# A change to a kernel

A Trainium2 kernel in raw Bass for eight cores. Each change is traced through the code before it is run; then its result is given, and at the end why.

## The inputs

From the reference program:

~~~python
kernel_name = 'mk_hybrid_d1_jaxref_r4_8e6346'
~~~

The reference program's inputs, by name, type and shape, before any split over the cores:

~~~text
L0_attn_a_x: float32 [16, 512, 256]
L0_attn_a_time_maa_x: float32 [1, 1, 256]
L0_attn_a_time_maa_w: float32 [1, 1, 256]
L0_attn_a_time_maa_k: float32 [1, 1, 256]
L0_attn_a_time_maa_v: float32 [1, 1, 256]
L0_attn_a_time_maa_r: float32 [1, 1, 256]
L0_attn_a_maa_w1: float32 [256, 128]
L0_attn_a_maa_w2: float32 [4, 32, 256]
L0_attn_a_decay_w1: float32 [256, 64]
L0_attn_a_decay_w2: float32 [64, 256]
L0_attn_a_time_decay: float32 [1, 1, 256]
L0_attn_a_time_faaaa: float32 [1, 16, 1, 1, 16]
L0_attn_a_Wr: float32 [256, 256]
L0_attn_a_Wk: float32 [256, 256]
L0_attn_a_Wv: float32 [256, 256]
L0_attn_a_Wo: float32 [256, 256]
L0_attn_a_ln_g: float32 [256]
L0_attn_a_ln_b: float32 [256]
L0_attn_b_Wq: float32 [256, 256]
L0_attn_b_Wk: float32 [256, 256]
L0_attn_b_Wv: float32 [256, 256]
L0_attn_b_Wb: float32 [256, 8]
L0_attn_b_ln_w: float32 [256]
L0_attn_b_ln_b: float32 [256]
L0_ffn_router_weight: float32 [16, 256]
L0_ffn_e_bias: float32 [16]
L0_ffn_gate_w: float32 [16, 128, 256]
L0_ffn_up_w: float32 [16, 128, 256]
L0_ffn_down_w: float32 [16, 256, 128]
L0_ffn_sh_gate_w: float32 [256, 256]
L0_ffn_sh_up_w: float32 [256, 256]
L0_ffn_sh_down_w: float32 [256, 256]
~~~

## The kernel

This version passes the check below. Parts that the changes do not touch are left out, as marked.

~~~python
import concourse.bass as bass
from concourse import mybir
from contextlib import ExitStack
CORES, ROWS, T, C = 8, 2, 512, 256
P = 128
NT = T // P
NH = C // P
E, EH = 16, 128
NS = 2
NE = NS + E
SLOTS = 4
RH, RN, RQ = 16, 16, 64
# ... lines 13 to 25 left out
SCHEDULE_1 = """
    norm_x.0 decay_weights mix_in.0 rates_first.0 mix_first.0 squares.0 mix.0.0 mix.0.1 use.0.0 mix.0.2
# ... lines 28 to 106 left out
class Ring:
    def __init__(self, sem, tag, banks, names):
        self.banks, self.turn = banks, {name: n for n, name in enumerate(names)}
        self.filled = sem(f"{tag}_filled")
        self.emptied = [sem(f"{tag}{i}_emptied") for i in range(3)]
# ... lines 112 to 132 left out
def hybrid_layers(nc, x, maa, maa_w1, maa_w2, decay_w1, decay_w2, time_decay, u_col, w_rkvo, ln_a,
# ... lines 134 to 139 left out
    with ctx:
        def sb(name, shape, dt=f32, stack=ctx):
            return stack.enter_context(nc.sbuf_tensor(name, shape, dt))
# ... lines 143 to 186 left out
        class Norms:
            def __init__(self, sem, names):
                self.turn = {name: n + 1 for n, name in enumerate(names)}
                self.var, self.rstd = sem("norm_var"), sem("norm_rstd")
                self.done = [sem(f"normed{row}") for row in range(ROWS)]
# ... lines 192 to 212 left out
        class Ffn:
# ... lines 214 to 216 left out
            def __init__(self, sem, stack, tag, runs, big, first_waits=(), before_route={}, early={}, silu=False):
                self.runs, self.first_waits, self.before_route = runs, first_waits, before_route
                self.s = sem.group("ffn", " ".join(self.PER_RUN))
# ... lines 220 to 320 left out
            def act_route(self, act, k):
                self.wait(act, "lg", k, 1)
                act.activation(self.sc[:, :], CBK[:, 0:NT * E], ACT.Tanh, scale=0.5 / XS).then_inc(self.s["th"], 1)
# ... lines 324 to 326 left out
            def act_gate(self, act, k, e, a):
# ... lines 328 to 336 left out
                else:
                    act.activation(self.th[:, :], GB[:, :], ACT.Tanh, scale=FG[:, e:e + 1]).then_inc(self.s["tanh"], 1)
# ... lines 339 to 400 left out
                if a < NH - 1:
                    if e > 0:
                        self.lo_step(dve, False, k, e - 1)
                    return
                if self.silu:
                    return
                self.wait(dve, "tanh", k, e + 1)
                dve.scalar_tensor_tensor(self.th[:, :], self.th[:, :], 1.0, GB[:, :], ALU.add, ALU.mult)\
                   .then_inc(self.s["gd"], 1)
            def dve_up(self, dve, k, e, a):
                th = self.th[:, :]
                if a < NH - 1:
                    if e >= NS:
                        r = e - NS
                        self.wait(dve, self.gated, k, e + 1)
                        self.wait(dve, f"spread{r % SLOTS}", k, 16 * (r // SLOTS + 1))
                        dve.tensor_tensor(th, th, self.spread[r % SLOTS], ALU.mult).then_inc(self.s["wd"], 1)
                    return
                if e < NS:
                    self.wait(dve, self.gated, k, e + 1)
                else:
                    self.wait(dve, "wd", k, e - NS + 1)
                self.wait(dve, "u", k, e + 1)
                if e >= 1 or k > 0:
                    self.wait(dve, "lo", k, e)
                dve.scalar_tensor_tensor(self.h[:, :], UBK[:, :], self.up_factor[:, e:e + 1], th, ALU.mult, ALU.mult).then_inc(self.s["h"], 1)
            def dve_out(self, dve, k):
                xr = X[self.runs[k][0]]
                for n, bank in enumerate((YA, YB)):
                    self.wait(dve, *(("ya", k, 1), ("dn", k, NE))[n])
                    dve.scalar_tensor_tensor(xr[:, 2 * n:2 * n + 2, :], bank[:, :].rearrange("p (t c) -> p t c", c=C),
                                             FO[:, :], xr[:, 2 * n:2 * n + 2, :], ALU.mult, ALU.add).then_inc(self.s["res"], 1)
            def on_vector(self, dve, link):
                return {"ffn_turn": lambda k: self.dve_turn(dve, k),
                        "rank_groups": lambda k: self.dve_rank_groups(dve, link, k),
                        "rank_experts": lambda k: self.dve_rank_experts(dve, link, k),
                        "weigh": lambda k: self.dve_weigh(dve, link, k),
                        "g": lambda k, e, a: self.dve_gate(dve, k, e, a),
                        "u": lambda k, e, a: self.dve_up(dve, k, e, a),
                        "d": lambda k, e, part: self.lo_step(dve, False, k, e) if (e, part) == (NE - 1, 0) else None,
                        "ffn_out": lambda k: self.dve_out(dve, k)}
        with ExitStack() as stack:
            sem = Sems(stack)
            def t(name, shape, dt=f32):
                return sb(name, shape, dt, stack)
            MAA = t("MAA", [P, 5, NH])
            W1, W2 = t("W1", [P, NH, P]), t("W2", [P, C])
            DW1, DWM = t("DW1", [P, NH, 64]), t("DWM", [P, RH])
            UC, UB = t("UC", [P, NH]), t("UB", [P, NH, P])
            WR = t("WR", [P, 4, NH, C])
            LNA = t("LNA", [P, 2, NH])
            GD32, U32 = t("gate_down32", [P, NE * C]), t("up32", [P, NE * C])
            G32, U32v = (w[:, :].rearrange("p (a n) -> p a n", a=NH) for w in (GD32, U32))
            D32 = GD32[:, :].rearrange("p (e n) -> p e n", e=NE)
            wd = WD[:, :, :, :].rearrange("p s e n -> p (s e n)")
            SQ = wd.bitcast(f32).rearrange("p (a n) -> p a n", a=NH)
            SQ16 = wd.bitcast(bf16).rearrange("p (m a n) -> p m a n", m=2, a=NH)
            ONE = t("one", [P, 1], bf16)
            WARM = t("warm", [P, 2])
            N2, RN_, NM = (t(n, [P, 2 * NE]) for n in ("norm2", "rnorm", "norm"))
            MX, MB = t("mx", [2 * NE, 1]), t("mb", [2 * NE, P])
            MS, RS, NN, RR = (t(n, [P, 2 * NE]) for n in ("ms", "rs", "nn", "rr"))
            DM, DX, DSQ, DR = (t(n, [P, 1]) for n in ("dm", "dx", "dsq", "dr"))
            DM2 = t("dm2", [P, NH])
            DXB = t("dxb", [1, P])
            XT, XX = t("xt", [P, NH, T + 1]), t("xx", [P, NH, T])
            TM, DT = t("tm", [P, T]), t("dt", [P, T])
            XF = t("xf", [P, 2, NH, T])
            u32_parts = [U32[:, n * NH * T:(n + 1) * NH * T] for n in range(3)]
            KK, VV = ([t(n, [P, NT, C])[:, :, :], u32_parts[m].rearrange("p (t c) -> p t c", c=C)]
                      for m, n in enumerate(("k", "v")))
            RT = [t("rT", [P, NH, T])[:, :, :], u32_parts[2].rearrange("p (a t) -> p a t", a=NH)]
            WE, DEC, WS = ([t(f"{n}{row}", shape) for row in range(ROWS)] for n, shape in (
                ("we", [P, NT * RH]), ("dec", [P, 2, NT * RH]), ("ws", [P, NH, NT, 2])))
            WX = [N[row][:, :, :].rearrange("p t c -> p (t c)") for row in range(ROWS)]
            KT, PR = t("kT", [P, NH, T]), t("rk", [P, NH, T])
            RX = t("rx", [P, NH, 8, P])
            WM, EW = t("wm", [P, 2, 512]), t("ew", [P, 2, 2, 512])
            KWP = t("kwp", [P, 2, C])
            S = t("s", [P, 2, NH, P])
# ... lines 481 to 487 stand in the diff
            w = sem.group("w", "sq norm root pow turn max rs scaled hi lo dn dsq most dpow dscaled dhi done")
            R = [sem.group(f"r{row}", "xx mixin mixed wx dec prod rx0 rx1 wm used kw s yv yr yn")
                 for row in range(ROWS)]
            norms = Norms(sem, [("x", *s[1:]) if s[0] == "norm_x" else ("y", *s[1:]) for s in ORDER_1
                                if s[0] in ("norm_x", "project_y")])
            def fills(step):
                name, n = step[0], step[1:]
                return {"mix_in": [("x", *n, 0), ("x", *n, 1)], "mix_first": [("m", *n)],
                        "mix": [("mix", *n, 0), ("mix", *n, 1)],
                        "use": [(n[0], fill) for fill in (("dt",), ("k0", "k1"), ("v0", "v1"), ("r0", "r1"))[n[-1] % 4]] if n else [],
                        "decay_rates": [("w", *n)], "decays": [("dec", *n)], "prep": [("kT", *n, 0), ("kT", *n, 1)],
                        "args": [("arg", *n, 0), ("arg", *n, 1)], "scores": [("score", *n, 0), ("score", *n, 1)],
                        "intra": [("diag", *n), ("kv", *n)], "inter": [("y", *n)],
                        "turn_y": [("yT", *n)], "project_y": [("o", *n)]}.get(name) or []
            def fills_of(on_second):
                return [name for s in ORDER_1 for name in fills(s) if on_second_ring(s) == on_second]
            def on_second_ring(step):
                return step[1] == 1 and step[0] in ("mix_in", "mix_first", "mix", "use", "decay_rates", "decays")
            first, second = Ring(sem, "ring", banks[5:], fills_of(False)), Ring(sem, "ffn_ring", banks[:3], fills_of(True))
            def early(row):
                return second if row == 1 else first
            late = first
            ffn = Ffn(sem, stack, "fa", [(0, (norms.done[0], 1 + NT), True)],
                      big=(GD32[:, 0:1024].rearrange("p (a t) -> p a t", a=NH),
                           GD32[:, 1024:2048].bitcast(f16).rearrange("p (s a t) -> p s a t", s=2, a=NH),
                           GD32[:, 2048:3072].bitcast(f16).rearrange("p (b s t) -> p b s t", b=2, s=2),
                           GD32[:, 3072:3584], GD32[:, 3584:4096],
                           [GD32[:, 4096:4608]] + [U32[:, 3072 + n * T:3584 + n * T] for n in range(3)]),
                      first_waits=((w["lo"], 4 * NH), (w["done"], 2), (ld_route, 2 * 16)),
                      before_route={0: lambda pe: second.wait_empty(pe)})
            with nc.Block() as block:
                @block.sync
                def _(sp):
                    sp.dma_start(X[0][:, :, :], x_rows[0]).then_inc(x_in[0], 16)
                    sp.dma_start(CC32[:, :], c32).then_inc(ld_consts, 16)
                    for dst, src in ((MAA[:, :, :], maa.rearrange("p (f a) -> p f a", a=NH)),
                                     (W1[:, :, :], maa_w1.rearrange("(a p) n -> p a n", p=P)),
                                     (W2[:, :], maa_w2.rearrange("f k n -> (f k) n")),
                                     (DW1[:, :, :], decay_w1.rearrange("(a p) n -> p a n", p=P)),
                                     (DW2, decay_w2), (TD, time_decay.unsqueeze(0)), (UC[:, :], u_col)):
                        sp.dma_start(dst, src).then_inc(ld_mix, 16)
                    for dst, src in ((WR[:, :, :, :], w_rkvo.rearrange("f (a p) n -> p f a n", p=P)),
# ... lines 530 to 535 stand in the diff
                    sp.dma_start(WRT[:, :, :], router.rearrange("(a p) n -> p a n", p=P)).then_inc(ld_route, 16)
                    sp.dma_start(EB[:, :], e_bias.unsqueeze(0).to_broadcast([P, E])).then_inc(ld_route, 16)
                    sp.wait_ge(w["hi"], NH)
                    sp.wait_ge(w["lo"], 2 * NH)
                    sp.dma_start(D32, down.rearrange("e p n -> p e n")).then_inc(w_in[2], 16)
                    follow(ORDER_1, ffn.on_sync(sp))
                @block.tensor
                def _(pe):
                    def norms_sum(m):
                        pe.wait_ge(p_zero, 1)
                        pe.wait_ge(w["sq"], NH * (m + 1))
                        for e in range(NE):
                            for a in range(NH):
                                last = pe.matmul(YA[:, m * NE + e:m * NE + e + 1], SQ16[:, m, a, e * EH:e * EH + EH],
                                                 ONE[:, :], start=a == 0, stop=a == NH - 1)
                        last.then_inc(w["norm"], 1)
                    def norms_turn():
                        pe.wait_ge(ld_consts, 16)
                        pe.wait_ge(w["turn"], 1)
                        pe.transpose(YA[0:2 * NE, P:2 * P], NM[:, :], ident[:, :]).then_inc(w["norm"], 1)
                    def norms_max():
                        pe.wait_ge(w["max"], 1)
                        pe.matmul(YA[:, 2 * P:2 * P + 2 * NE], MB[:, :], ident[0:2 * NE, 0:2 * NE], start=True, stop=True)\
                          .then_inc(w["norm"], 1)
                    def down_turn():
                        pe.wait_ge(w["turn"], 2)
                        pe.transpose(YB[0:1, 0:P], DM[:, :], ident[:, :]).then_inc(w["norm"], 1)
                    def down_max():
                        pe.wait_ge(w["max"], 2)
                        pe.matmul(YB[:, P:P + 1], DXB[:, :], ident[0:1, 0:1], start=True, stop=True).then_inc(w["norm"], 1)
                    def mix_in(row):
                        pe.wait_ge(ld_consts, 16)
                        pe.wait_ge(norms.done[row], 1)
                        for a in range(NH):
                            b = early(row).take(pe, ("x", row, a))
                            for i in range(NT):
                                last = pe.transpose(b[:, i * P:i * P + P], N[row][:, i, a * P:a * P + P], ident[:, :])
                            last.then_inc(early(row).filled, 1)
                    def mix_first(row):
                        b = early(row).take(pe, ("m", row))
                        pe.wait_ge(ld_mix, 7 * 16)
                        for a in range(NH):
                            pe.wait_ge(R[row]["mixin"], a + 1)
                            last = pe.matmul(b[:, :], W1[:, a, :], XF[:, 1, a, :], start=a == 0, stop=a == NH - 1)
                        last.then_inc(early(row).filled, 1)
                    def mix(row, f):
                        early(row).released(pe, ("m", row))
                        part = slice(32 * f, 32 * f + 32)
                        for a in range(NH):
                            pe.matmul(early(row).take(pe, ("mix", row, f, a))[:, :], W2[part, a * P:a * P + P], TM[part, :],
                                      start=True, stop=True, tile_position=(32 * f, 0)).then_inc(early(row).filled, 1)
                    def use(row, f):
                        pe.wait_ge(R[row]["mixed"], f + 1)
                        pe.wait_ge(ld_proj, 3 * 16)
                        ring, xf = early(row), XF[:, f % 2, :, :]
                        if f == 0:
                            b = ring.take(pe, (row, "dt"))
                            for a in range(NH):
                                last = pe.matmul(b[0:64, :], DW1[:, a, :], xf[:, a, :], start=a == 0, stop=a == NH - 1)
                            last.then_inc(ring.filled, 1)
                        elif f < 3:
                            for n in range(2):
                                b = ring.take(pe, (row, f"{'_kv'[f]}{n}"))
                                for j in range(2):
                                    i = 2 * n + j
                                    for a in range(NH):
                                        last = pe.matmul(b[:, j * C:j * C + C], xf[:, a, i * P:i * P + P],
                                                         WR[:, f, a, :], start=a == 0, stop=a == NH - 1)
                                last.then_inc(ring.filled, 1)
                        else:
                            for n in range(NH):
                                b = ring.take(pe, (row, f"r{n}"))
                                for a in range(NH):
                                    last = pe.matmul(b[:, :], WR[:, 0, a, n * P:n * P + P], xf[:, a, :],
                                                     start=a == 0, stop=a == NH - 1)
                                last.then_inc(ring.filled, 1)
                    def decay_rates(row):
                        b = early(row).take(pe, ("w", row))
                        pe.wait_ge(d_weights, 1)
                        early(row).released(pe, (row, "dt"))
# ... lines 616 to 665 left out
                    def intra(row, i):
                        b = late.take(pe, ("diag", row, i))
                        pe.wait_ge(d_weights, 1)
# ... lines 669 to 714 left out
                def _(act):
# ... lines 716 to 729 left out
                        act.wait_ge(w["dn"], 2)
                        act.activation(SQ[:, :, :].rearrange("p a n -> p (a n)"), GD32[:, :], ACT.Square).then_inc(w["dsq"], 1)
                    def down_parts(n):
                        half = slice(NE // 2 * n, NE // 2 * (n + 1))
                        act.wait_ge(w["dscaled"], 1)
                        act.copy(WD[:, 0, half, :], D32[:, half, :]).then_inc(w["dhi"], 1)
                    def mix_in(row):
                        if row == 1:
                            act.wait_ge(R[0]["mixed"], 4)
                        for a in range(NH):
                            b = early(row).wait_fill(act, ("x", row, a))
                            act.copy(XT[:, a, 1:T + 1], b[:, :]).then_inc(early(row).empty(("x", row, a)), 1)
                    def mix_first(row):
                        b = early(row).wait_fill(act, ("m", row))
                        act.activation(TM[:, :], b[:, :], ACT.Tanh).then_inc(early(row).empty(("m", row)), 1)
                    def use(row, f):
                        ring = early(row)
                        if f == 0:
                            b = ring.wait_fill(act, (row, "dt"))
                            if row == 0:
                                act.wait_ge(d_weights, 1)
                            act.activation(DT[0:64, :], b[0:64, :], ACT.Tanh).then_inc(ring.empty((row, "dt")), 1)
                            return
                        if row == 1 and f == 1:
                            act.wait_ge(w["lo"], 4 * NH)
                        for n in range(2):
                            name = (row, f"{'_kvr'[f]}{n}")
                            b = ring.wait_fill(act, name)
                            if f < 3:
                                dst = (None, KK, VV)[f][row][:, 2 * n:2 * n + 2, :]
                                act.copy(dst, b[:, :].rearrange("p (t c) -> p t c", c=C)).then_inc(ring.empty(name), 1)
                            else:
                                act.copy(RT[row][:, n, :], b[:, :]).then_inc(ring.empty(name), 1)
                    def decay_rates(row):
                        b = early(row).wait_fill(act, ("w", row))
                        act.activation(WE[row][:, :], b[:, 0:NT * RH], ACT.Exp).then_inc(early(row).empty(("w", row)), 1)
                    def decays(row):
                        b = early(row).wait_fill(act, ("dec", row))
                        act.activation(DEC[row][:, :, :], b[:, 0:128].rearrange("p (a n) -> p a n", a=2), ACT.Exp)\
                           .then_inc(R[row]["dec"], 1)
                        act.activation(WS[row][:, :, :, :].rearrange("p a t c -> p (a t c)"), b[:, 128:144], ACT.Exp)\
                           .then_inc(early(row).empty(("dec", row)), 1)
                    def prep(row):
                        for a in range(NH):
                            b = late.wait_fill(act, ("kT", row, a))
                            if row == 1:
                                act.wait_ge(R[0]["prod"], 1)
                            act.copy(KT[:, a, :], b[:, :]).then_inc(late.empty(("kT", row, a)), 1)
                    def args(row, i):
                        for n in range(2):
                            b = late.wait_fill(act, ("arg", row, i, n))
                            if i >= 2:
                                act.wait_ge(R[row]["used"], i - 1)
                            elif row == 1:
                                act.wait_ge(R[0]["used"], NT - 1 + i)
                            act.activation(EW[:, i % 2, n, :], b[:, :], ACT.Exp).then_inc(late.empty(("arg", row, i, n)), 1)
                    def spread(row, i):
                        if i >= 1:
                            late.wait_fill(act, ("score", row, i - 1, 1))
                        elif row == 1:
                            late.wait_fill(act, ("score", 0, NT - 1, 1))
                        for h in range(8):
                            last = act.activation(RX[:, 1, h, :], RT[row][:, 1, i * P:i * P + P], ACT.Copy,
                                                  scale=K32["heads8"][:, h:h + 1])
                        last.then_inc(R[row]["rx1"], 1)
                    def spread_first(row):
                        act.wait_ge(ld_consts, 16)
                        for n in range(2):
                            early(row).released(act, (row, f"r{n}"))
                        spread(row, 0)
                    def spread_next(row, i):
                        spread(row, i + 1)
                    def turn_y(row, i):
                        b = late.wait_fill(act, ("yT", row, i))
                        for a in range(NH):
                            last = act.activation(YT[:, a * P:a * P + P], b[:, a * P:a * P + P], ACT.Identity,
                                                  bias=LNA[:, 1, a:a + 1], scale=LNA[:, 0, a:a + 1])
                        last.then_inc(late.empty(("yT", row, i)), 1)
                    stages = dict(squares=squares, high=high, down_square=down_square, down_parts=down_parts,
                                  mix_in=mix_in, mix_first=mix_first, use=use, decay_rates=decay_rates, decays=decays,
# ... lines 810 to 816 stand in the diff
                    link = linker(dve, d_chain)
                    def norms_root():
                        dve.wait_ge(w["norm"], 2)
                        dve.tensor_scalar(N2[:, :], YA[:, 0:2 * NE], TINY, None, ALU.max).then_inc(w["root"], 1)
                        dve.wait_ge(w["root"], 1)
                    def norms_turn():
                        dve.wait_ge(w["pow"], 1)
                        dve.tensor_tensor(NM[:, :], N2[:, :], RN_[:, :], ALU.mult).then_inc(w["turn"], 1)
                        dve.wait_ge(w["turn"], 1)
                        dve.tensor_tensor(NN[:, 0:NE], NM[:, 0:NE], NM[:, NE:], ALU.mult)
                        link(dve.tensor_tensor(RR[:, 0:NE], RN_[:, 0:NE], RN_[:, NE:], ALU.mult))
                    def norms_max():
                        dve.wait_ge(w["norm"], 3)
                        link(dve.tensor_reduce(MX[:, :], YA[0:2 * NE, P:2 * P], AX.X, ALU.max))
                        dve.tensor_copy(MB[:, :], MX[:, :].to_broadcast([2 * NE, P])).then_inc(w["max"], 1)
                    def factors():
                        dve.wait_ge(w["norm"], 4)
                        link(dve.tensor_scalar(MS[:, :], YA[:, 2 * P:2 * P + 2 * NE], 1.0 / FULL, None, ALU.mult))
                        link(dve.reciprocal(RS[:, :], MS[:, :]))
                        dve.tensor_scalar(FG[:, :], MS[:, 0:NE], 0.5 / XS, None, ALU.mult)
                        dve.tensor_scalar(FS[:, :], MS[:, 0:NE], 1.0 / XS, None, ALU.mult)
                        link(dve.tensor_tensor(FU[:, :], MS[:, NE:], RR[:, 0:NE], ALU.mult))
                        link(dve.tensor_scalar(FU[:, :], FU[:, :], HS / XS, None, ALU.mult))
                        link(dve.tensor_tensor(FH[:, :], MS[:, 0:NE], MS[:, NE:], ALU.mult))
                        link(dve.tensor_tensor(FH[:, :], FH[:, :], RR[:, 0:NE], ALU.mult))
                        dve.tensor_scalar(FH[:, :], FH[:, :], 0.5 * HS / (XS * XS), None, ALU.mult).then_inc(w["rs"], 1)
                    def down_norms(n):
                        half = slice(NE // 2 * n, NE // 2 * (n + 1))
                        dve.wait_ge(w_in[2], 16)
                        dve.tensor_tensor(D32[:, half, :], D32[:, half, :],
                                          NN[:, half].unsqueeze(2).to_broadcast([P, NE // 2, C]), ALU.mult).then_inc(w["dn"], 1)
                    def down_most(a):
                        dve.wait_ge(w["dsq"], 1)
                        dve.tensor_reduce(DM2[:, a:a + 1], SQ[:, a, :], AX.X, ALU.max).then_inc(w["most"], 1)
                    def down_turn():
                        dve.wait_ge(w["most"], NH)
                        dve.tensor_reduce(DM[:, :], DM2[:, :], AX.X, ALU.max).then_inc(w["turn"], 1)
                    def down_max():
                        dve.wait_ge(w["norm"], 5)
                        link(dve.tensor_reduce(DX[0:1, :], YB[0:1, 0:P], AX.X, ALU.max))
                        link(dve.tensor_scalar(DX[0:1, :], DX[0:1, :], TINY, None, ALU.max))
                        dve.tensor_copy(DXB[:, :], DX[0:1, :].to_broadcast([1, P])).then_inc(w["max"], 1)
                    def down_root():
                        dve.wait_ge(w["norm"], 6)
                        dve.tensor_copy(DSQ[:, :], YB[:, P:P + 1]).then_inc(w["root"], 1)
                    def down_scale():
                        dve.wait_ge(w["dpow"], 1)
                        link(dve.tensor_scalar(DR[:, :], DR[:, :], FULL, None, ALU.mult))
                        dve.tensor_scalar(D32, D32, DR[:, :], None, ALU.mult).then_inc(w["dscaled"], 1)
                        link(dve.reciprocal(FO[:, :], DR[:, :]))
                        dve.tensor_scalar(FO[:, :], FO[:, :], 1.0 / HS, None, ALU.mult)
                    def down_parts(n):
                        half = slice(NE // 2 * n, NE // 2 * (n + 1))
                        dve.wait_ge(w["dhi"], n + 1)
                        dve.tensor_tensor(WD[:, 1, half, :], D32[:, half, :], WD[:, 0, half, :], ALU.subtract).then_inc(w["done"], 1)
                    def decay_weights():
                        dve.wait_ge(ld_consts, 16)
                        dve.wait_ge(ld_mix, 7 * 16)
                        dve.wait_ge(p_zero, 1)
                        dve.memset(XT[:, :, 0:1], 0.0)
                        dve.memset(DT[64:128, :], 1.0)
                        link(dve.tensor_reduce(DWM[0:64, :], DW2.rearrange("p (h n) -> p h n", n=RN), AX.X, ALU.add))
                        link(dve.tensor_reduce(DWM[64:65, :], TD.rearrange("p (h n) -> p h n", n=RN), AX.X, ALU.add))
                        dve.tensor_scalar(DWM[0:64, :], DWM[0:64, :], 1.0 / RN, None, ALU.mult)
                        dve.tensor_scalar(DWM[64:65, :], DWM[64:65, :], 1.0 / RN, None, ALU.mult)
                        for a in range(NH):
                            last = dve.tensor_scalar(UB[:, a, :], K32["same16"][:, :], UC[:, a:a + 1], None, ALU.mult)
                        last.then_inc(d_weights, 1)
                    def norm_x(row):
                        dve.wait_ge(x_in[row], 16)
                        norms.moments(dve, link, row, (0, NT))
                        norms.standardise(dve, row, (0, NT), ("x", row))
                    def mix_in(row):
                        if row == 1:
                            dve.wait_ge(R[0]["mixed"], 4)
                            first.wait_fill(dve, (0, "r1"))
                        dve.wait_ge(ld_mix, 7 * 16)
                        for a in range(NH):
                            early(row).released(dve, ("x", row, a))
                            dve.tensor_tensor(XX[:, a, :], XT[:, a, 0:T], XT[:, a, 1:T + 1], ALU.subtract)\
# ... lines 897 to 982 left out
                    stages = dict(norms_root=norms_root, norms_turn=norms_turn, norms_max=norms_max,
                                  factors=factors, down_norms=down_norms, down_most=down_most, down_turn=down_turn,
                                  down_max=down_max, down_root=down_root, down_scale=down_scale, down_parts=down_parts,
                                  decay_weights=decay_weights, norm_x=norm_x, mix_in=mix_in, mix=mix,
# ... lines 987 to 990 left out
                def _(pool):
# ... lines 992 to 1075 left out
                    pool.memset(WARM[:, :], 0.0).then_inc(warm, 1)
                    pool.memset(ONE[:, :], 1.0)
                    pool.memset(KWP[:, :, :], 0.0)
                    pool.memset(DWM[:, :], 0.0).then_inc(p_zero, 1)
                    pool.wait_ge(p_zero, 1)
# ... lines 1081 to 1085 left out
            sem.end()
        with ExitStack() as stack:
            sem = Sems(stack)
# ... lines 1089 to 1110 left out
            d_chain, vp_zero, warm2 = sem("dve_chain"), sem("values_cleared"), sem("warm_tile2")
            WARM2 = t("warm2", [P, 2])
            ld_delta, ld_eye, stored = sem("delta_loaded"), sem("eye_loaded"), sem("outputs_stored")
            D = [sem.group(f"d{row}", "zero kb vbb ov orr kc sq ss rn kh turn exp a st0 st1 mat inv tst mul "
                                      "tz tld ks vs up s o os") for row in range(ROWS)]
            norms = Norms(sem, [("x", s[1]) if s[0] == "norm_x2" else ("y", s[1], s[2]) for s in ORDER_2
# ... lines 1117 to 1126 left out
            first, second = Ring(sem, "ring", banks[5:], fills_of(False)), Ring(sem, "ffn_ring", banks[:3], fills_of(True))
# ... lines 1128 to 1131 left out
            ffn = Ffn(sem, stack, "fb", [(1, None, True), (0, (norms.done[0], 1 + NT), True), (1, (norms.done[1], 1 + NT), True)],
# ... lines 1133 to 1139 left out
            with nc.Block() as block:
# ... lines 1141 to 1295 left out
                def _(act):
# ... lines 1297 to 1300 left out
                    def project(row, i):
# ... lines 1302 to 1308 left out
                        act.activation(SG[:, i % 2, 0:C], b[:, C:2 * C], ACT.Tanh, scale=0.5)
                        b = early(row).wait_fill(act, ("qb", row, i))
                        act.activation(SG[:, i % 2, C:C + DH], b[:, C:C + DH], ACT.Tanh, scale=0.5)
# ... lines 1312 to 1357 left out
                def _(dve):
                    link = linker(dve, d_chain)
# ... lines 1360 to 1508 left out
            sem.end()
# ... lines 1510 to 1576 left out
~~~

## The check

Each version is built for the chip and then run in the instruction-level simulator with its race detector on. The run must end, and the outputs must be finite and agree with the reference within bounds. A version can fail by a data race, a semaphore race, a deadlock, NaN or inf, wrong values, a read of memory that it has not written, or a refusal by the build. The simulator fills memory that was never written with NaN and refuses most reads of bytes that still belong to an earlier tile. The race detector takes semaphore waits and drains, with what follows from them, as order. Queue order serves between TensorE's matmuls and transposes, except in the row-tile case below; on another engine it does not order a compute instruction's write after an earlier compute instruction's read, whatever the distance. It also counts as data races, when nothing orders them, two engines on one PSUM bank and 32-partition quadrant, reads included; two matmuls from different row tiles of one tiling mode into one bank and quadrant; and two Pool instructions in which different Q7 cores both read or both write the same 16 partitions, the cores being counted from each operand's start partition. A wait on an engine's compute instruction covers its earlier compute instructions. Most reads of SBUF or PSUM bytes last written under another tensor's name are refused, padding included.

## Change 1, to the kernel above

~~~diff
--- before.py
+++ after.py
@@ -481,7 +481,7 @@
             SM, Y, YN, YT, DV = t("sm", [P, NH, P]), t("y", [P, C]), t("yn", [P, C]), t("yT", [P, C]), t("dv", [P, C])
             ystats, ymv, yve = (t(n, [P, NT, k]) for n, k in (("yst", 6), ("ymv", 2), ("yve", 2)))
             DW2, TD = YN[0:64, :], YT[0:1, :]
-            d_chain, p_zero, d_weights, warm = sem("dve_chain"), sem("pool_cleared"), sem("decay_weights"), sem("warm_tile")
+            d_chain, p_zero, d_weights, warm, tables = (sem(n) for n in ("dve_chain", "pool_cleared", "decay_weights", "warm_tile", "tables_loaded"))
             ld_consts, ld_mix, ld_proj, ld_route = (sem("loaded_" + n) for n in ("consts", "mix", "projections", "router"))
             x_in = [sem(f"x{row}_loaded") for row in range(ROWS)]
             w_in = [sem(n) for n in ("gate_loaded", "up_loaded", "down_loaded")]
@@ -530,6 +530,7 @@
                                      (LNA[:, :, :], ln_a.rearrange("p (f a) -> p f a", a=NH)),
                                      (CC16[:, :], c16)):
                         sp.dma_start(dst, src).then_inc(ld_proj, 16)
+                    sp.wait_ge(tables, 1)
                     sp.dma_start(G32, gate.rearrange("(a p) n -> p a n", p=P)).then_inc(w_in[0], 16)
                     sp.dma_start(U32v, up.rearrange("(a p) n -> p a n", p=P)).then_inc(w_in[1], 16)
                     sp.dma_start(X[1][:, :, :], x_rows[1]).then_inc(x_in[1], 16)
@@ -810,7 +811,7 @@
                                   prep=prep, args=args, spread_first=spread_first, spread_next=spread_next, turn_y=turn_y)
                     act.wait_ge(ld_proj, 3 * 16)
                     act.wait_ge(warm, 1)
-                    act.activation(WARM[:, 1:2], WARM[:, 0:1], ACT.Tanh)
+                    act.activation(WARM[:, 1:2], WARM[:, 0:1], ACT.Tanh).then_inc(tables, 1)
                     follow(ORDER_1, ffn.on_scalar(act), stages)
                 @block.vector
                 def _(dve):
~~~

### Trace

1. Hunks in order.
 - Hunk 1: the four-name unpack becomes a five-name unpack from a generator, adding semaphore `tables` ("tables_loaded").
 - Hunk 2: the sync queue gets `sp.wait_ge(tables, 1)` between the `ld_proj` loads and the loads of `G32`, `U32v`, `X[1]`, `WRT`, `EB`.
 - Hunk 3: the warm-up Tanh on `WARM` gets `.then_inc(tables, 1)`.
 - No buffer, bank, shape or index changes.

2. Hunk 1, the names. The left side has `d_chain, p_zero, d_weights, warm, tables`, five; the tuple has "dve_chain", "pool_cleared", "decay_weights", "warm_tile", "tables_loaded", five in the same order. The generator is consumed at once, while `sem` is the `Sems` of the first stack. The earlier four keep their meanings.

3. Does one more semaphore exceed the supply? The Trainium skill gives 256 per NeuronCore. The printed first-phase groups are 17 for `w`, 14 names times two rows (28) for `R`, 4 in `Norms` and 4 in each of two rings (8). The single names are 5 in the changed line, 4 loads, 2 in `x_in` and 3 in `w_in`. That makes 71, and the `ffn` group's list is left out. The second phase has its own stack, with about 30 names for each of two rows in `D`. The printed part is below the 256 on the core, of which some are reserved, so one more likely has room as far as the lines show.

4. Hunk 2, can the sync wait be met? Before it the queue issues `X[0]` (`x_in[0]` 16), `CC32` (`ld_consts` 16), seven `ld_mix` loads (112) and three `ld_proj` loads (48). None of these issues sits behind a printed wait. So `ld_proj` can reach 48 without passing the new wait.

5. The producer side. ScalarE's printed order is `act.wait_ge(ld_proj, 3 * 16)`, `act.wait_ge(warm, 1)`, the Tanh, then `follow(ORDER_1, ...)`. The waits inside `mix_in`, `use`, `down_parts` and the others are in stage bodies that `follow` calls later. The three `ld_proj` loads give 48, so the first wait passes. The increment is on the activation itself, so it fires on completion.

6. Does `warm` depend on a load now held back? The line is `pool.memset(WARM[:, :], 0.0).then_inc(warm, 1)`. Pool lines 992 to 1075 stand before it and are left out; whether any is more than a definition is not shown. The memset reads no input, and the next printed lines memset `ONE`, `KWP` and `DWM` for `p_zero`. As printed, the chain is Pool memset, `warm` 1, Tanh, `tables` 1, sync continues. No edge in it comes from `w_in`, `x_in[1]` or `ld_route`, so no cycle appears.

7. Could a consumer of a held load block ScalarE before the Tanh? VectorE's `norm_x` for row 1 waits `x_in[1]`, the squares need `w_in`, and the FFN's first waits include `ld_route` at 32. Those engines may stall until the loads land. ScalarE's Tanh needs none of their results, so each stall ends. Sync's later waits, `w["hi"]` at `NH` and `w["lo"]` at `2 * NH`, come after the loads that feed them, as before.

8. Does the later issue open a data race? The held DMAs keep their destinations and semaphores `w_in[0]`, `w_in[1]`, `x_in[1]`, `ld_route`. A reader of `GD32` or `U32` waiting on those counts still waits for landing. Could an early writer now come before the load into the same bytes? `KK[1]`, `VV[1]`, `RT[1]` lie in `U32`, and `use` for row 1 at f == 1 waits `w["lo"]` at `4 * NH`, the splitting of the loaded weights; that count follows `w_in`. The added wait only adds order before these loads.

9. Semaphore race on `tables`: one increment of 1, one wait for 1, no second producer printed. The increment of 1 is a compute increment, which the rules allow. Its value is left to `sem.end()`, as for the other single semaphores; that body is left out.

10. Operand check: the Tanh still reads `WARM[:, 0:1]`, written under that name by Pool and ordered by `warm`, and writes `WARM[:, 1:2]`. Adding an increment changes no operand, and no arithmetic changes.

11. Weighing: the riskiest new access is the sync wait, which could close a cycle with the loads behind it. It is closed by the `ld_proj` loads standing ahead of it and the Tanh standing ahead of `follow`. The remaining doubt is Pool's unseen lines before the `WARM` memset. The forecast is a pass, with loads starting later.

Verdict before the run: it passes the check (chance of passing: 95 in 100).

### Result

The version passed the check.

## Why change 1 passed

A near version deadlocked:

~~~text
DeadlockException: Deadlock detected!
simulate(): machine quiescent with 25 timeline(s) still parked — deadlock:
  core 0 I-118: parked on SemWait { wait: SyncWait { sync_type: semaphore, id: 132, ant_name: Some("r0_mixin"), wait_mode: sem_ge_imm, wait_value: Some(1), wait_reg: None }, receive_overhead_ns: 29 }
  core 0 I-1574: parked on SemWait { wait: SyncWait { sync_type: semaphore, id: 107, ant_name: Some("loaded_projections"), wait_mode: sem_ge_imm, wait_value: Some(48), wait_reg: None }, receive_overhead_ns: 4 }
[cut]
~~~

From that version to this one:

~~~diff
--- before.py
+++ after.py
@@ -527,9 +527,9 @@
                                      (DW2, decay_w2), (TD, time_decay.unsqueeze(0)), (UC[:, :], u_col)):
                         sp.dma_start(dst, src).then_inc(ld_mix, 16)
-                    sp.wait_ge(tables, 1)
                     for dst, src in ((WR[:, :, :, :], w_rkvo.rearrange("f (a p) n -> p f a n", p=P)),
                                      (LNA[:, :, :], ln_a.rearrange("p (f a) -> p f a", a=NH)),
                                      (CC16[:, :], c16)):
                         sp.dma_start(dst, src).then_inc(ld_proj, 16)
+                    sp.wait_ge(tables, 1)
                     sp.dma_start(G32, gate.rearrange("(a p) n -> p a n", p=P)).then_inc(w_in[0], 16)
                     sp.dma_start(U32v, up.rearrange("(a p) n -> p a n", p=P)).then_inc(w_in[1], 16)
~~~

The place that could break is the pair of waits facing each other. `sp.wait_ge(tables, 1)` needs the ScalarE Tanh, and that Tanh stands behind `act.wait_ge(ld_proj, 3 * 16)`, which needs the three `ld_proj` loads from the same sync queue. A queue takes its instructions in order, so a load behind the wait cannot be issued before the wait ends.

This version issues the `WR`, `LNA` and `CC16` loads first. They give 48 on `ld_proj`, ScalarE passes, `warm` reaches 1 from the Pool memset, the Tanh raises `tables`, and sync goes on to `G32`. None of those steps needs a load held behind the wait.

In the near version the wait stood before the `ld_proj` loop. Then sync waited for `tables`, ScalarE waited for `ld_proj`, and neither could move. The message shows core 0 I-1574 parked on "loaded_projections" at 48, which by the code is likely the ScalarE wait before the Tanh, although use() on TensorE waits for the same count. I-118, parked on "r0_mixin" at 1, is likely TensorE in mix_first, downstream of the stall. The sync entry is not in the part of the message printed.

The deciding rule comes from the code: the loads that satisfy a wait must be issued before any wait on their own queue that depends on it.

On a chip. No chip run of this version is shown, and a pass in the simulator leaves that open.

The trace in hindsight. The forecast was right. Steps 4 and 5 decided it: the `ld_proj` loads stand ahead of the new wait, and the Tanh needs only `ld_proj` and `warm`. Step 3 miscounts: `R` has 15 names in each row, not 14, so its two rows give 30 and the printed sum is 73, not 71; the 17 names in `w` and the 5 in the unpack are right. The sum is still below the 256 on the core, of which some are reserved, and the step's conclusion stands. Step 6 leaned on Pool lines left out before the `WARM` memset, and step 9 left the body of `sem.end()` open; the pass settles both for the simulator. The semaphore supply with the unseen `ffn` group is settled for the build too.

To carry over. When a wait is added to a queue that also issues loads, follow the awaited increment back through every earlier wait on its engine, and check that each load those waits need is issued ahead of the new wait.
